# A change to a kernel

A Trainium2 kernel in raw Bass. Each change is traced through the code before it is run; then its result is given, and at the end why.

## The inputs

From the reference program:

~~~python
kernel_name = 'mk_gnn_ffn_d1_gnn_r32_94fe14'
~~~

The reference program's inputs, by name, type and shape:

~~~text
x: float32 [625, 512]
src: int32 [20000]
dst: int32 [20000]
L0_gnn_W: float32 [512, 512]
L0_gnn_b_w: float32 [512]
L0_gnn_a: float32 [1024]
L0_gnn_b_a: float32 []
L0_ffn_Wr: float32 [512, 8]
L0_ffn_br: float32 [8]
L0_ffn_W1: float32 [8, 512, 512]
L0_ffn_b1: float32 [8, 512]
L0_ffn_W2: float32 [8, 512, 512]
L0_ffn_b2: float32 [8, 512]
~~~

## The kernel

This version passes the check below. Parts that the changes do not touch are left out, as marked.

~~~python
from contextlib import ExitStack
import concourse.bass as bass
from concourse import mybir
F32 = mybir.dt.float32
BF16 = mybir.dt.bfloat16
F32R = mybir.dt.float32r
I32 = mybir.dt.int32
U32 = mybir.dt.uint32
ALU = mybir.AluOpType
ACT = mybir.ActivationFunctionType
AX_X = mybir.AxisListType.X
N = 625
D = 512
E = 20000
NE = 8
NB = 5
BP = N // NB
KB = D // 128
EPS = 1e-5
SLOPE = 0.2
MAX_W = 3e38
MIN_DEN = 1e-38
CH = 125
NCH = E // CH
EP = NCH // 2
SW = BP + 1
WC = 114
WINDOWS = [(14, 90)] * 2 + [(6, 106)] * 2 + [(2, 114)] * 8 + [(6, 106)] * 2 + [(14, 90)] * 2
SAME_WINDOW = ((slice(0, 8, 7), 0), (slice(1, 7, 5), 2), (slice(2, 6), 4))
GN = 100
NG = -(-N // GN)
NP = NG * GN
GW = GN * NB
BAT = 10
NBAT = -(-NCH // BAT)
EARLY_AGG = (152,) * NB
BUSY_START = 13
BEFORE_ORDER = 5
EVICT_AT = {3: (0, 1), 9: (2,), 10: (3,), 11: (4,), 12: (5,), 13: (6,)}
SMALL_AFTER = 10
STATS_AT = {1: 2, 2: 3, 4: 4}
W_TURNS = (2, 3, 0, 1)
RB = 8
XW = 112
RING = RB * BAT
OHW = SW + WC
CAP = 128
ROUNDS = -(-N // CAP)
ROW = D + 5
GATE, TOK, MEAN, VAR, RSTD = D, D + 1, D + 2, D + 3, D + 4
HALF = D // 2
BASE_L, SD, SS_HIGH, SS_LOW, LOGIT, ONE = 0, NE, NE + 1, NE + 2, NE + 3, 2 * NE + 3
H0 = ONE + 1
HW0 = H0 + HALF
HXW = HW0 + HALF
AGG0 = NE + 1
NCAT = 3 + NE
FAR = 65536.0
BASE = 4096.0
ROUND = 1.5 * 2.0 ** 23
NO_TOKEN = 1 << 20
SPLIT_FROM = 0
NEAR = 2
WBUF = 4
def window_start(c):
    return c // 32 * (32 * CH * N * NB // E) + c % 32 // 8 * 156 + c % 8 // 2 * 39 + c % 2 * 20 - 48
IDENTITY, BANDS, ONES_B, PADDING, ORDER = range(1, 6)
def gnn_ffn(nc, x, src, dst, w_gnn, b_w, a, b_a, w_r, b_r, w1, b1, w2, b2, out):
    ctx = ExitStack()
    with ctx:
        offset = {}
        def sb(name, shape, dt=F32):
            offset[name] = -(-nc.sbuf_base // 32) * 32
            return ctx.enter_context(nc.sbuf_tensor(name, shape, dt))
        def over(host, skip, name, shape):
            return nc.alloc_sbuf_tensor_at(name, shape, F32R, offset=offset[host] + 4 * skip)
        def sem(name):
            return ctx.enter_context(nc.semaphore(name))
        rows = sb("rows", [BP, NB, ROW])
        xn = sb("xn", [BP, NB, D])
        xnT = sb("xnT", [128, KB, N])
        hx = sb("hx", [BP, NB, HXW])
        wexp_xsT = sb("wexp_xsT", [128, NB * NP])
# ... lines 84 to 96 left out
        bias = wt_fill[0:BP, 2 * 1024 + 128:2 * 1024 + 128 + HXW]
# ... lines 98 to 106 left out
        w1_sb = sb("w1_sb", [128, WBUF, KB, D])
        w2_sb = sb("w2_sb", [128, WBUF, KB, D])
        ring_xs = sb("ring_xs", [128, RING * OHW // 2])
        ring = ring_xs[:, :].bitcast(BF16).rearrange("p (s w) -> p s w", s=RING)
        xs = ring_xs[:, 0:NE * ROW].rearrange("p (e r) -> p e r", e=NE)
        b2_bc = ring_xs[:, NE * ROW:NE * (ROW + D)].rearrange("p (e n) -> p e n", e=NE)
        hot_near = ring_xs[0:BP, NE * (ROW + D):NE * (ROW + D) + NB * NEAR * CAP].rearrange("p (b n) -> p b n", b=NB)
        xs_n, xsT, h1T = (wexp_xsT[:, i * 2 * D:(i + 1) * 2 * D] for i in range(3))
        xs_n = xs_n.rearrange("p (s n) -> p s n", s=2)
        xsT = xsT.rearrange("p (s k n) -> p s k n", s=2, k=KB)
        h1T = h1T.rearrange("p (s k n) -> p s k n", s=2, k=KB)
        w2_hi = [over("xnT", 0, "w2_hi0", [128, KB, D]), over("wg", 0, "w2_hi1", [128, KB, D])]
        h1_hi = over("wt_fill", 0, "h1_hi", [128, 2, KB, CAP])
# ... lines 120 to 138 left out
        lower = sb("lower", [BP, BP], BF16)
        bad = sb("bad", [128, 6])
        bad_limit = sb("bad_limit", [128, 6])
        flags = sb("flags", [1, 2], I32)
        stats = sb("stats", [BP, 2, 6])
        mv = sb("mv", [BP, NB, 2])
        rstd1 = sb("rstd1", [BP, NB])
        vare = sb("vare", [BP, 2, NB])
        std1 = sb("std1", [BP, NB])
        base_l = sb("base_l", [BP, NB, NE])
        minus_half = sb("minus_half", [BP, 1])
        shift1 = sb("shift1", [BP, 2, NB])
        warm = sb("warm", [BP, 1])
# ... lines 152 to 158 left out
        emin = sb("emin", [BP, NB])
        hot = sb("hot", [BP, NB, NE], BF16)
        gate_e = sb("gate_e", [BP, NB, NE])
        gsum = sb("gsum", [BP, NB])
        prod = sb("prod", [BP, NB, NE])
        rank = sb("rank", [BP, NB])
        over = sb("over", [BP, NB])
        under = sb("under", [BP, NB])
        slot_i = sb("slot_i", [BP, NB], I32)
        slot_f = sb("slot_f", [BP, NB])
        novr = sb("novr", [BP, 1])
        xs_dram = nc.dram_tensor("xs_dram", [NE * CAP, ROW], F32, kind="Internal").ap()
        pairs = [ctx.enter_context(nc.psum_tensor(f"pair{i}", [128, 2, 512], F32)) for i in range(4)]
# ... lines 172 to 191 left out
        near_bank = [pb[2], pb[5]]
# ... lines 193 to 223 left out
        var_ready = sem("var_ready")
# ... lines 225 to 252 left out
        x2_ready = sem("x2_ready")
# ... lines 254 to 258 left out
        gates_exp = sem("gates_exp")
# ... lines 260 to 267 left out
        gen_used = sem("gen_used")
        gen_counted = sem("gen_counted")
        gen_wt = sem("gen_wt")
        first_redone = sem("first_redone")
        agg_half = sem("agg_half")
        agg_done = sem("agg_done")
        xn2_ready = sem("xn2_ready")
        hot_near_made = sem("hot_near_made")
        near_placed = [sem(f"near_placed{i}") for i in range(NEAR)]
        over_made = sem("over_made")
        over_summed = sem("over_summed")
        over_flag = sem("over_flag")
        slots_ready = sem("slots_ready")
        slot_f_ready = sem("slot_f_ready")
        rows_scattered = sem("rows_scattered")
# ... lines 283 to 285 left out
        xsT_ready = sem("xsT_ready")
# ... lines 287 to 301 left out
        def rows_of(t, b, w=D):
            return t[b * BP:(b + 1) * BP, 0:w]
        SPLIT = range(SPLIT_FROM, NE)
        HALVES = [(0, 1), (1, 1), (0, 0), (1, 0), (2, 0), (3, 0), (4, 0), (2, 1), (3, 1), (4, 1)]
        def copies(b, t):
            return HALVES.index((b, t)) + 1
        @block.sync
        def _(sp):
            def load_x(b):
                sp.dma_start(rows[0:XW, b, 0:D], x[b * BP:b * BP + XW, :]).then_inc(x_loaded[b], 16)
# ... lines 312 to 328 left out
            def load_weights(r, e):
                n = r * NE + e
                if not (isinstance(n, int) and n < WBUF):
                    sp.wait_ge(l2_done, n - WBUF + 1)
                sp.dma_start(w1_sb[:, e % WBUF, :, :],
                             w1[e].rearrange("(k p) f -> p k f", p=128)).then_inc(w_loaded[e], 16)
                sp.dma_start(w2_sb[:, e % WBUF, :, :],
                             w2[e].rearrange("(k p) f -> p k f", p=128)).then_inc(w_loaded[e], 16)
            def load_slots(r):
                sp.wait_ge(rows_scattered, (r + 1) * (16 * NB))
                for e in (2, 0, 3, 1, *range(4, NE)):
                    sp.dma_start(xs[:, e, :], xs_dram[e * CAP:(e + 1) * CAP, :]).then_inc(xs_loaded[e], 16)
# ... lines 341 to 358 left out
        def _(pool):
            chain = [0]
            def link(ins):
                chain[0] += 1
                ins.then_inc(pool_chain, 1)
                pool.wait_ge(pool_chain, chain[0])
# ... lines 365 to 383 left out
            def inv_std(b):
                pool.wait_ge(var_ready, b + 1)
                nc.gpsimd.tensor_tensor(rstd1[:, b:b + 1], vare[:, 0, b:b + 1], minus_half[:, :], ALU.pow).then_inc(rstd_ready, 1)
            for b in range(3):
                inv_std(b)
            pool.wait_ge(ba_loaded, 16)
            nc.gpsimd.tensor_scalar(ba_part[:, 0:1], ba_bc[:, :], 1.0 - SLOPE, None, ALU.mult)
            nc.gpsimd.tensor_scalar(ba_part[:, 1:2], ba_bc[:, :], SLOPE, None, ALU.mult).then_inc(ba_parts_made, 1)
            for b in range(3, NB):
                inv_std(b)
            nc.gpsimd.memset(zeros_b[:, :], 0.0)
            nc.gpsimd.memset(ones_b[:, :], 1.0).then_inc(consts_made, 1)
            pool.wait_ge(wx_copied, 1)
            nc.gpsimd.memset(wexp[:, :, N:NP], 0.0).then_inc(consts_made, 1)
            pool.wait_ge(br_loaded, 16)
            nc.gpsimd.tensor_scalar(minus_br[:, :], br_bc[:, :], -1.0, None, ALU.mult).then_inc(minus_br_made, 1)
            pool.wait_ge(rstd_ready, NB)
            link(nc.gpsimd.tensor_tensor(std1[:, :], vare[:, 0, :], rstd1[:, :], ALU.mult))
            pool.wait_ge(h_copied, 2 * NB)
            nc.gpsimd.tensor_tensor(base_l[:, :, :], hx[:, :, BASE_L:BASE_L + NE],
                                    std1[:, :].unsqueeze(2).to_broadcast([BP, NB, NE]), ALU.mult).then_inc(base_scaled, 1)
# ... lines 405 to 407 left out
            nc.gpsimd.iota(iota_g[:, :], pattern=[[1, GW]], base=0, channel_multiplier=0,
                           allow_small_or_imprecise_dtypes=True)
            link(nc.gpsimd.memset(lower[:, :], 1.0))
            nc.gpsimd.affine_select(out=lower[:, :], in_=lower[:, :], compare_op=ALU.is_gt, fill=0.0,
                                    base=0, pattern=[[1, BP]], channel_multiplier=-1).then_inc(consts_made, 1)
            def inv_std2(b):
                pool.wait_ge(var_ready, NB + b + 1)
                link(nc.gpsimd.tensor_tensor(rows[:, b, RSTD:RSTD + 1], vare[:, 1, b:b + 1], minus_half[:, :], ALU.pow))
                pool.sem_inc(rstd_ready, 1)
                nc.gpsimd.tensor_scalar(shift1[:, 1, b:b + 1], rows[:, b, MEAN:MEAN + 1], rows[:, b, RSTD:RSTD + 1],
                                        -1.0, ALU.mult, ALU.mult).then_inc(shift_ready, 1)
            slot_bound = pool.to_reg(NE * CAP - 1)
            token_bound = pool.to_reg(N - 1)
            def scatter_rows(r, b):
                pool.wait_ge(slots_ready, r * NB + b + 1)
                pool.sem_inc(pool_gate, 1)
                pool.indirect_dma_start(
                    out=xs_dram, out_offset=bass.IndirectOffsetOnAxis(ap=slot_i[:, b:b + 1].bitcast(U32), axis=0),
                    in_=rows[:, b, :], in_offset=None, bounds_check=slot_bound,
                    oob_is_err=False).then_inc(rows_scattered, 16)
            def scatter_out(r):
                for e in range(NE):
                    pool.wait_ge(y_ready, r * NE + e + 1)
                    pool.sem_inc(pool_gate, 1)
                    pool.indirect_dma_start(
                        out=out, out_offset=bass.IndirectOffsetOnAxis(ap=xs[:, e, TOK:TOK + 1].bitcast(U32), axis=0),
                        in_=xs[:, e, 0:D], in_offset=None, bounds_check=token_bound,
                        oob_is_err=False).then_inc(out_written, 16)
            pool.wait_ge(fill_stored, 16)
            inv_std2(0)
            for b in range(NB):
# ... lines 439 to 441 left out
            scatter_out(0)
            pool.wait_ge(out_written, 16 * NE)
            pool.wait_ge(over_flag, 1)
            more = pool.value_load(flags[0:1, 1:2])
            with pool.If(more != 0):
# ... lines 447 to 453 left out
        def _(act):
# ... lines 455 to 460 left out
            def centre(b):
                act.wait_ge(mean_ready, b + 1)
                nc.scalar.activation(xn[:, b, :], rows[:, b, 0:D], ACT.Identity, bias=mv[:, b, 0:1],
                                     scale=-1.0).then_inc(xn_ready, 1)
            def copy_xnT(b):
                act.wait_ge(xn_turned, b + 1)
                nc.scalar.activation(xnT[:, :, b * BP:(b + 1) * BP],
                                     turn_bank[b % 2][:, 0:KB * BP].rearrange("p (k n) -> p k n", k=KB), ACT.Copy,
                                     scale=-1.0).then_inc(xnT_ready, 1)
            def copy_w_turn(j):
                act.wait_ge(w_turned, j + 1)
                nc.scalar.copy(w_turn[:, W_TURNS[j], :], w_turn_bank[j % 2][:, :]).then_inc(w_turn_copied, 1)
            def fill_bias():
                act.wait_ge(consts_summed, 1)
                act.wait_ge(bias_zeroed, 1)
                act.wait_ge(ba_parts_made, 1)
                for i in range(2):
                    nc.scalar.activation(bias[:, SS_HIGH + i:SS_HIGH + i + 1], const_ps[:, i:i + 1], ACT.Identity,
                                         bias=ba_part[:, i:i + 1])
                nc.scalar.copy(bias[:, LOGIT:LOGIT + NE], const_ps[:, 2:2 + NE]).then_inc(bias_made, 1)
            def copy_wx():
                act.wait_ge(wxT_done, 1)
                nc.scalar.copy(wxT[:, :], wxT_ps).then_inc(wxT_copied, 1)
# ... lines 484 to 513 left out
            for i, (at, q) in enumerate(SAME_WINDOW):
                for t in range(2):
                    rel = key_d[0:CH, 1, :, 0].rearrange("p (g c) -> p g c", g=8)[:, at, :]
                    nc.scalar.activation(outside_k[0:CH, t, :].rearrange("p (g c) -> p g c", g=8)[:, at, :], rel, ACT.Relu,
                                         bias=bad_limit[0:CH, 2 * i + t:2 * i + t + 1], scale=1.0 if t else -1.0,
                                         accum_out=bad[0:CH, 2 * i + t:2 * i + t + 1]).then_inc(bad_made, 1)
            act.wait_ge(consts_made, IDENTITY)
            for k in range(NB):
                act.wait_ge(h_copied, copies(k, 0))
                nc.scalar.activation(diag[:, k, :], ident[0:BP, 0:BP], ACT.Copy,
                                     scale=hx[:, k, SD:SD + 1]).then_inc(diag_ready, 1)
            def exp_leaky(k):
                act.wait_ge(leaky_made, k + 1)
                nc.scalar.activation(wexp[:, k, 0:N], wexp[:, k, 0:N], ACT.Exp,
                                     bias=hx[:, k, SS_LOW:SS_LOW + 1]).then_inc(wexp_ready, 1)
            act.wait_ge(sdst_done, 1)
            nc.scalar.activation(sd_low[:, :], sdst, ACT.Copy, scale=SLOPE).then_inc(sd_ready, 1)
            for k in range(NB):
                exp_leaky(k)
            def high_w2(e):
                act.wait_ge(w_loaded[e], 32)
                if e < 2:
                    act.wait_ge(h_done, 2 * NB)
                else:
                    act.wait_ge(l2_done, e - 1)
                nc.scalar.copy(w2_hi[e % 2][:, :, :], w2_sb[:, e % WBUF, :, :]).then_inc(w2_hi_made, 1)
            high_w2(0)
            high_w2(1)
            def normalise_row(b):
                act.wait_ge(shift_ready, b + 1)
                nc.scalar.activation(xn[:, b, :], rows[:, b, 0:D], ACT.Identity, bias=shift1[:, 1, b:b + 1],
                                     scale=rows[:, b, RSTD:RSTD + 1]).then_inc(xn2_ready, 1)
            def gate(b):
                act.wait_ge(lmin_ready, b + 1)
                nc.scalar.activation(gate_e[:, b, :], lg[:, b, :], ACT.Exp, bias=lmin[:, b:b + 1], scale=-1.0,
                                     accum_out=gsum[:, b:b + 1]).then_inc(gates_exp, 1)
            for b in range(NB):
                normalise_row(b)
                gate(b)
            def round_act(r):
                static = isinstance(r, int)
                def copy_xsT(e):
                    act.wait_ge(xs_turned, r * NE + e + 1)
                    if not (static and e < 2):
                        act.wait_ge(l1_done, r * NE + e - 1)
                    nc.scalar.copy(xsT[:, e % 2, :, :],
                                   xsT_bank[e % 2][:, :].rearrange("p (k n) -> p k n", k=KB)).then_inc(xsT_ready, 1)
                def copy_near(i):
                    act.wait_ge(near_placed[i], 1)
                    nc.scalar.copy(xsT[:, i, :, :],
                                   near_bank[i][:, :].rearrange("p (k n) -> p k n", k=KB)).then_inc(xsT_ready, 1)
                if static:
                    copy_near(0)
                    copy_near(1)
                else:
                    copy_xsT(0)
                for e in range(NE):
                    relu(r, e)
                    if e + 1 < NE and not (static and e + 1 < NEAR):
                        copy_xsT(e + 1)
                    if static and 2 <= e + 1 < NE:
                        high_w2(e + 1)
            def relu(r, e):
                act.wait_ge(l1_half, r * NE + e + 1)
                if not (isinstance(r, int) and e < 2):
                    act.wait_ge(l2_done, r * NE + e - 1)
                for f in range(2):
                    last = nc.scalar.activation(h1T[:, e % 2, f, :], l1_bank[e % 2][0][:, f * CAP:(f + 1) * CAP], ACT.Relu,
                                                bias=b1T[:, e * KB + f:e * KB + f + 1])
                    if isinstance(r, int) and e in SPLIT:
                        last = nc.scalar.activation(h1_hi[:, e % 2, f, :], l1_bank[e % 2][0][:, f * CAP:(f + 1) * CAP],
                                                    ACT.Relu, bias=b1T[:, e * KB + f:e * KB + f + 1])
                last.then_inc(relu_act, 1)
# ... lines 587 to 593 left out
        def _(dve):
            chain = [0]
            def link(ins):
                chain[0] += 1
                ins.then_inc(dve_chain, 1)
                dve.wait_ge(dve_chain, chain[0])
            def make_keys():
                dve.wait_ge(edges_loaded, 2 * 16)
                link(nc.vector.tensor_copy(edge_f[:, :, :, :], edge_i[:, :, :, :]))
                srcf, dstf, hi = edge_f[:, 0, :, :], edge_f[:, 1, :, :], hi_f[:, :, :]
                link(nc.vector.tensor_scalar(hi, srcf, float(BP // 2), 1.0 / BP, ALU.subtract, ALU.mult))
                link(nc.vector.tensor_scalar(hi, hi, ROUND, ROUND, ALU.add, ALU.subtract))
                nc.vector.scalar_tensor_tensor(key_f[:, 0, :, :], hi, -float(BP), srcf, ALU.mult, ALU.add)
                nc.vector.scalar_tensor_tensor(key_f[:, 1, :, :], dstf, float(NB), hi, ALU.mult,
                                               ALU.add).then_inc(keys_made, 1)
            def block_stats(b):
                dve.wait_ge(x_loaded[b], 16)
                link(nc.vector.bn_stats(stats[:, b % 2, :], rows[:, b, 0:D]))
                nc.vector.bn_aggr(mv[:, b, :], stats[:, b % 2, :]).then_inc(mean_ready, 1)
                dve.wait_ge(mean_ready, b + 1)
                nc.vector.tensor_scalar(vare[:, 0, b:b + 1], mv[:, b, 1:2], EPS, None, ALU.add).then_inc(var_ready, 1)
# ... lines 615 to 655 left out
            def weigh(g, ready, ps, done):
                at = bass.ds(g * GN, GN)
                dve.wait_ge(*ready)
                nc.vector.scalar_tensor_tensor(wt[:, :, at], wexp[:, :, at], MAX_W,
                                               ps[0:BP, 0:GW].rearrange("p (n k) -> p k n", k=NB),
                                               ALU.min, ALU.mult).then_inc(done, 1)
            def weigh_band(g):
                weigh(g, (counts_done, g + 1), count_bank[g], wt_done)
            def leaky(k):
                dve.wait_ge(sd_ready, 1)
                nc.vector.scalar_tensor_tensor(wexp[:, k, 0:N], sdst, hx[:, k, SS_HIGH:SS_HIGH + 1], sd_low[:, :],
                                               ALU.add, ALU.max).then_inc(leaky_made, 1)
            def evict_h(i):
                b, t = HALVES[i]
                at = slice(HW0, HXW) if t else slice(0, HW0)
                dve.wait_ge(h_done, i + 1)
                dve.wait_ge(rstd_ready, b + 1)
                if i == 0:
                    dve.wait_ge(bias_loaded, 16)
                elif i == 2:
                    dve.wait_ge(bias_made, 1)
                nc.vector.scalar_tensor_tensor(hx[:, b, at], h_bank[i % 3][0:BP, 0:at.stop - at.start], rstd1[:, b:b + 1],
                                               bias[:, at], ALU.mult, ALU.add).then_inc(h_copied, 1)
# ... lines 679 to 705 left out
            with dve.If(outside != 0):
# ... lines 707 to 710 left out
                with dve.Fori(0, NG) as g:
# ... lines 712 to 716 left out
                    weigh(g, (gen_counted, g + 1), gen_bank, gen_wt)
                    nc.vector.tensor_scalar(keyT[0:CH, 1, :], keyT[0:CH, 1, :], -float(GW), None, ALU.add).then_inc(gen_wt, 1)
                    dve.wait_ge(gen_wt, g * 2 + 3)
                dve.wait_ge(first_redone, NB)
            def invert_den(b):
                link(nc.vector.tensor_scalar(den[:, b % 2, 0:1], agg_pair[b % 2][0:BP, 0, NE:NE + 1], MIN_DEN, None, ALU.max))
                link(nc.vector.reciprocal(den[:, b % 2, 1:2], den[:, b % 2, 0:1]))
            def add_gnn(b):
                pair, rden = agg_pair[b % 2], den[:, b % 2, 1:2]
                if b < NB - 1:
                    dve.wait_ge(agg_done, b + 1)
                    invert_den(b)
                    halves = rows[:, b, 0:D].rearrange("p (t n) -> p t n", t=2)
                    nc.vector.scalar_tensor_tensor(halves, pair[0:BP, :, AGG0:AGG0 + HALF], rden, halves, ALU.mult,
                                                   ALU.add).then_inc(x2_ready, 1)
                    dve.wait_ge(x2_ready, b + 1)
                    link(nc.vector.bn_stats(stats[:, 0, :], rows[:, b, 0:D]))
                    link(nc.vector.bn_aggr(rows[:, b, MEAN:MEAN + 2], stats[:, 0, :]))
                else:
                    dve.wait_ge(agg_half, 1)
                    invert_den(b)
                    for t in range(2):
                        if t:
                            dve.wait_ge(agg_done, NB)
                        half = rows[:, b, t * HALF:(t + 1) * HALF]
                        ins = nc.vector.scalar_tensor_tensor(half, pair[0:BP, t, AGG0:AGG0 + HALF], rden, half, ALU.mult, ALU.add)
                        if t:
                            ins.then_inc(x2_ready, 1)
                            dve.wait_ge(x2_ready, NB)
                        else:
                            link(ins)
                        link(nc.vector.bn_stats(stats[:, t, :], half))
                    link(nc.vector.bn_aggr(rows[:, b, MEAN:MEAN + 2], stats[:, :, :].rearrange("p s c -> p (s c)")))
                nc.vector.tensor_scalar(vare[:, 1, b:b + 1], rows[:, b, VAR:VAR + 1], EPS, None, ALU.add).then_inc(var_ready, 1)
                nc.vector.scalar_tensor_tensor(raw[:, b, :], pair[0:BP, 0, 0:NE], rden, base_l[:, b, :], ALU.mult,
                                               ALU.add).then_inc(raw_ready, 1)
            def choose(b):
                dve.wait_ge(raw_ready, b + 1)
                dve.wait_ge(rstd_ready, NB + b + 1)
                link(nc.vector.scalar_tensor_tensor(lg[:, b, :], raw[:, b, :], rows[:, b, RSTD:RSTD + 1], minus_br[:, :],
                                                    ALU.mult, ALU.add))
                nc.vector.tensor_reduce(lmin[:, b:b + 1], lg[:, b, :], AX_X, ALU.min).then_inc(lmin_ready, 1)
                dve.wait_ge(lmin_ready, b + 1)
                link(nc.vector.scalar_tensor_tensor(cand[:, b, :], lg[:, b, :], lmin[:, b:b + 1], first_slot[:, :],
                                                    ALU.is_equal, ALU.mult))
                link(nc.vector.tensor_reduce(emin[:, b:b + 1], cand[:, b, :], AX_X, ALU.min))
                nc.vector.tensor_scalar(hot[:, b, :], cand[:, b, :], emin[:, b:b + 1], None,
                                        ALU.is_equal).then_inc(hot_ready, 1)
            def place_near(b):
                dve.wait_ge(slot_f_ready, b + 1)
                nc.vector.tensor_scalar(hot_near[:, b, :], iota_g[0:BP, 0:NEAR * CAP], slot_f[:, b:b + 1], None,
                                        ALU.is_equal).then_inc(hot_near_made, 1)
            def find_slot(b):
                dve.wait_ge(gates_exp, b + 1)
                nc.vector.reciprocal(rows[:, b, GATE:GATE + 1], gsum[:, b:b + 1])
                dve.wait_ge(hot_ready, b + 1)
                dve.wait_ge(ranks_done, b + 1)
                link(nc.vector.tensor_tensor_reduce(out=prod[:, b, :], in0=rank_bank[0:BP, b * NE:(b + 1) * NE],
                                                    in1=hot[:, b, :], scale=1.0, scalar=BASE, op0=ALU.mult, op1=ALU.add,
                                                    accum_out=rank[:, b:b + 1]))
                link(nc.vector.tensor_scalar(over[:, b:b + 1], rank[:, b:b + 1], BASE + CAP, FAR, ALU.is_ge, ALU.mult))
                nc.vector.scalar_tensor_tensor(slot_i[:, b:b + 1], rank[:, b:b + 1], emin[:, b:b + 1], over[:, b:b + 1],
                                               ALU.add, ALU.add).then_inc(slots_ready, 1)
                nc.vector.scalar_tensor_tensor(slot_f[:, b:b + 1], rank[:, b:b + 1], emin[:, b:b + 1], over[:, b:b + 1],
                                               ALU.add, ALU.add).then_inc(slot_f_ready, 1)
            def split_w2(e):
                dve.wait_ge(w2_hi_made, e + 1)
                nc.vector.tensor_tensor(w2_lo[:, e % WBUF, :, :], w2_sb[:, e % WBUF, :, :],
                                        w2_hi[e % 2][:, :, :].bitcast(F32), ALU.subtract).then_inc(w2_split, 1)
            dve.wait_ge(consts_made, ORDER)
            dve.wait_ge(minus_br_made, 1)
            dve.wait_ge(base_scaled, 1)
            for b in range(NB):
                add_gnn(b)
                if b >= 1:
                    find_slot(b - 1)
                    place_near(b - 1)
                choose(b)
            find_slot(NB - 1)
            place_near(NB - 1)
            nc.vector.tensor_reduce(novr[:, :], over[:, :], AX_X, ALU.add).then_inc(over_made, 1)
            dve.wait_ge(over_summed, 1)
            nc.vector.tensor_copy(flags[0:1, 1:2], over_sum).then_inc(over_flag, 1)
            def round_dve(r, step):
                static = isinstance(r, int)
                def n(e):
                    return r * NE + e + 1
                def normalise(e):
                    scale_x(e)
                    add_b2(e)
                def scale_x(e):
                    dve.wait_ge(xs_loaded[e], r * 16 + 16)
                    if not (static and e < 2):
                        dve.wait_ge(xs_turned, n(e) - 2)
                    nc.vector.tensor_scalar(xs_n[:, e % 2, :], xs[:, e, 0:D], xs[:, e, MEAN:MEAN + 1],
                                            xs[:, e, RSTD:RSTD + 1], ALU.subtract, ALU.mult).then_inc(xs_n_ready, 1)
                def add_b2(e):
                    dve.wait_ge(xs_loaded[e], r * 16 + 16)
                    dve.wait_ge(xs_n_ready, n(e))
                    nc.vector.scalar_tensor_tensor(xs[:, e, 0:D], b2_bc[:, e, :], xs[:, e, GATE:GATE + 1],
                                                   xs[:, e, 0:D], ALU.mult, ALU.add).then_inc(step, 1)
                def relu(e):
                    dve.wait_ge(l1_done, n(e))
# ... lines 820 to 828 left out
                    if static and e in SPLIT:
                        dve.wait_ge(relu_act, n(e))
                        dve.wait_ge(relu_dve, n(e))
                        nc.vector.tensor_tensor(h1_lo[:, e % 2, :, :], h1T[:, e % 2, :, :],
                                                h1_hi[:, e % 2, :, :].bitcast(F32), ALU.subtract).then_inc(h1_split, 1)
                def finish(e):
                    dve.wait_ge(l2_done, n(e))
                    dve.wait_ge(step, n(e))
                    nc.vector.scalar_tensor_tensor(xs[:, e, 0:D], l2_bank[e % 2][:, :], xs[:, e, GATE:GATE + 1],
                                                   xs[:, e, 0:D], ALU.mult, ALU.add).then_inc(y_ready, 1)
                if static:
                    dve.sem_inc(xs_n_ready, NEAR)
                    split_w2(0)
                else:
                    normalise(0)
                    normalise(1)
                for e in range(NE):
                    relu(e)
                    if static and e == 0:
# ... lines 848 to 865 left out
            with dve.If(more != 0):
                with dve.Fori(1, ROUNDS) as r:
                    dve.wait_ge(rows_scattered, r * (16 * NB))
                    nc.vector.tensor_scalar(rank[:, :], rank[:, :], -float(CAP), None, ALU.add).then_inc(round_chain, 1)
                    dve.wait_ge(round_chain, r * 4 - 3)
                    nc.vector.tensor_scalar(over[:, :], rank[:, :], BASE + CAP, FAR, ALU.is_ge, ALU.mult).then_inc(round_chain, 1)
                    nc.vector.scalar_tensor_tensor(under[:, :], rank[:, :], BASE, emin[:, :], ALU.is_lt,
                                                   ALU.mult).then_inc(round_chain, 1)
# ... lines 874 to 882 left out
        def _(pe):
            def keep_busy(n, bank):
                for _ in range(n):
                    nc.tensor.matmul(bank[:, 0:128], ones_f[:, :], ones_f[:, :], start=True, stop=True,
                                     skip_group_check=True)
# ... lines 888 to 890 left out
            def turn_keys():
                pe.wait_ge(keys_made, 1)
                for s in range(2):
                    for h in range(2):
                        at = s * NCH + h * EP
                        last = nc.tensor.transpose(key_bank[0:CH, at:at + EP], key_f[:, s, h, :], ident[0:EP, 0:EP])
                last.then_inc(keys_turned, 1)
            def turn_x(b):
                pe.wait_ge(xn_ready, b + 1)
                if b >= 2:
                    pe.wait_ge(xnT_ready, b - 1)
                for k in range(KB):
                    last = nc.tensor.transpose(turn_bank[b % 2][:, k * BP:(k + 1) * BP], xn[:, b, k * 128:(k + 1) * 128],
                                               ident[0:BP, 0:BP])
                last.then_inc(xn_turned, 1)
            def turn_columns():
                pe.wait_ge(cols_loaded, 2 * 16)
                nc.tensor.transpose(cols_ps, col_rows[:, :], ident[0:3 * KB, 0:3 * KB]).then_inc(cols_turned, 1)
            def turn_wr():
                pe.wait_ge(wr_loaded, 16)
                for e in range(NE):
                    last = nc.tensor.transpose(wrT_ps[:, e * KB:(e + 1) * KB],
                                               wr_rows[:, :].rearrange("k (p e) -> k e p", e=NE)[:, e, :], ident[0:KB, 0:KB])
                last.then_inc(wr_turned, 1)
            def sum_wr():
                pe.wait_ge(wr_copied, 1)
                for k in range(KB):
                    last = nc.tensor.matmul(wr_ps, ones_f[:, :], wr_sb[:, k, :], start=(k == 0), stop=(k == KB - 1),
                                            skip_group_check=True)
                last.then_inc(wr_summed, 1)
            def turn_b1():
                pe.wait_ge(b1_loaded, 16)
                pe.wait_ge(w_turn_copied, KB)
                nc.tensor.transpose(b1_ps, b1_rows[:, :], ident[0:NE * KB, 0:NE * KB]).then_inc(b1_turned, 1)
            def turn_w(j):
                if j >= 2:
                    pe.wait_ge(w_turn_copied, j - 1)
                elif j == 0:
                    pe.wait_ge(cols_copied, 1)
                at = W_TURNS[j]
                pe.wait_ge(wg_loaded[at // 2], 16)
                for k in range(KB):
                    last = nc.tensor.transpose(w_turn_bank[j % 2][:, k * 128:(k + 1) * 128],
                                               wg[:, k, H0 + at * 128:H0 + (at + 1) * 128], ident[:, :])
                last.then_inc(w_turned, 1)
            def times_columns():
                pe.wait_ge(w_turn_copied, KB)
                pe.wait_ge(cat_made, 1)
                pe.wait_ge(wr_centred, 1)
                pe.wait_ge(keys_copied, 1)
                for j in range(KB):
                    last = nc.tensor.matmul(wxT_ps, cat[:, j, :], w_turn[:, j, :], start=(j == 0), stop=(j == KB - 1))
                last.then_inc(wxT_done, 1)
            def turn_wx():
                pe.wait_ge(wxT_copied, 1)
                pe.wait_ge(bias_made, 1)
                for k in range(KB):
                    last = nc.tensor.transpose(wx_ps[:, k * NCAT:(k + 1) * NCAT], wxT[:, k * 128:(k + 1) * 128],
                                               ident[0:NCAT, 0:NCAT])
                last.then_inc(wx_done, 1)
            def sum_consts():
                pe.wait_ge(cat_b_made, 1)
                pe.wait_ge(w_turn_copied, KB - 1)
                for j in range(KB):
                    last = nc.tensor.matmul(const_ps, ones_f[:, 0:BP], cat_b[:, j, :], start=(j == 0),
                                            stop=(j == KB - 1), skip_group_check=True)
                last.then_inc(consts_summed, 1)
# ... lines 958 to 972 left out
            def test_windows():
                pe.wait_ge(bad_made, 6)
                pe.wait_ge(b1_copied, 1)
                for t in range(6):
                    last = nc.tensor.matmul(bad_sum, ones_f[0:CH, 0:1], bad[0:CH, t:t + 1], start=(t == 0), stop=(t == 5),
                                            skip_group_check=True)
                last.then_inc(bad_summed, 1)
            def repeat_sdst():
                for k in range(NB):
                    pe.wait_ge(diag_ready, k + 1)
                    for c0, c1 in ((k * BP, min((k + 1) * BP, 512)), (512, (k + 1) * BP)):
                        if c0 < c1:
                            last = nc.tensor.matmul(sdst[:, c0:c1], ones_f[0:BP, 0:BP], diag[:, k, c0 - k * BP:c1 - k * BP],
                                                    start=True, stop=True)
                last.then_inc(sdst_done, 1)
            def opens_bank(g):
                if g == 0:
                    pe.wait_ge(wr_centred, 1)
                elif g == 1:
                    pe.wait_ge(wxT_copied, 1)
                elif g == 2:
                    pe.wait_ge(bad_flag, 1)
                elif g < NG - 1:
                    pe.wait_ge(h_copied, len(HALVES))
                elif g == NG - 1:
                    pe.wait_ge(wt_done, 1)
# ... lines 999 to 1034 left out
            def multiply_half(b, k, t):
                to = agg_pair[b % 2][0:BP, 0, 0:AGG0 + HALF] if t == 0 else agg_pair[b % 2][0:BP, 1, AGG0:AGG0 + HALF]
                at = slice(LOGIT, HW0) if t == 0 else slice(HW0, HXW)
                return nc.tensor.matmul(to, wt[:, k, b * BP:(b + 1) * BP], hx[:, k, at], start=(k == 0), stop=(k == NB - 1))
            def multiply(b, k):
                multiply_half(b, k, 0)
                return multiply_half(b, k, 1)
            def count_batch(q):
                for c in range(q * BAT, min((q + 1) * BAT, NCH)):
                    count(c)
                    for i, at in enumerate(EARLY_AGG):
                        if at == c:
                            aggregate(i // NB, i % NB)
# ... lines 1048 to 1088 left out
            with pe.If(outside != 0):
                pe.wait_ge(wt_done, NG)
                with pe.Fori(0, NG) as g:
# ... lines 1092 to 1094 left out
                    with pe.Fori(0, NCH) as c:
                        pe.wait_ge(gen_made, g * NCH + c + 1)
                        nc.tensor.matmul(gen_bank[0:SW, 0:GW], gen_a[0:CH, :], gen_b[0:CH, :], start=False, stop=False,
                                         skip_group_check=True).then_inc(gen_used, 1)
                    nc.tensor.matmul(gen_bank[:, :], zeros_b[:, 0:128], zeros_b[:, :], start=False, stop=True,
                                     skip_group_check=True).then_inc(gen_counted, 1)
                pe.wait_ge(gen_wt, NG * 2 + 1)
                for k in range(NB):
                    multiply(0, k).then_inc(first_redone, 1)
            def order(b):
                pe.wait_ge(hot_ready, b + 1)
                if b >= 1:
                    pe.wait_ge(slots_ready, b)
                to = rank_bank[0:BP, b * NE:(b + 1) * NE]
                for t in range(b):
                    nc.tensor.matmul(to, ones_b[0:BP, 0:BP], hot[:, t, :], start=(t == 0), stop=False)
                nc.tensor.matmul(to, lower[:, :], hot[:, b, :], start=(b == 0), stop=True).then_inc(ranks_done, 1)
            pe.wait_ge(consts_made, ORDER)
            for b in range(NB - 1):
# ... lines 1114 to 1121 left out
            for t in range(2):
                for k in range(NB):
                    if (t, k) == (0, 2):
                        order(NB - 3)
                    last = multiply_half(NB - 1, k, t)
                last.then_inc(agg_half if t == 0 else agg_done, 1)
            order(NB - 2)
            def place(b, i):
                pe.wait_ge(hot_near_made, b + 1)
                pe.wait_ge(xn2_ready, b + 1)
                for k in range(KB):
                    last = nc.tensor.matmul(near_bank[i][:, k * CAP:(k + 1) * CAP], xn[:, b, k * 128:(k + 1) * 128],
                                            hot_near[:, b, i * CAP:(i + 1) * CAP], start=(b == 0 and k == 0),
                                            stop=(b == NB - 1), skip_group_check=True)
                if b == NB - 1:
                    last.then_inc(near_placed[i], 1)
            for b, i in [(b, i) for b in range(NB - 1) for i in range(NEAR)]:
                if (b, i) == (BEFORE_ORDER // NEAR, BEFORE_ORDER % NEAR):
                    order(NB - 1)
                place(b, i)
            for i in range(NEAR):
                place(NB - 1, i)
            pe.wait_ge(over_made, 1)
            nc.tensor.matmul(over_sum, novr[:, :], ones_f[0:BP, 0:1], start=True, stop=True).then_inc(over_summed, 1)
            def round_pe(r):
                static = isinstance(r, int)
                def n(e):
                    return r * NE + e + 1
                def turn(e):
                    pe.wait_ge(xs_n_ready, n(e))
                    if not (static and e < 2):
                        pe.wait_ge(xsT_ready, n(e) - 2)
                    for k in range(KB):
                        last = nc.tensor.transpose(xsT_bank[e % 2][:, k * CAP:(k + 1) * CAP],
                                                   xs_n[:, e % 2, k * 128:(k + 1) * 128], ident[:, :])
                    last.then_inc(xs_turned, 1)
                def layer1(e):
                    pe.wait_ge(xsT_ready, n(e))
                    pe.wait_ge(w_loaded[e], r * 32 + 32)
                    if not (static and e < 2):
                        pe.wait_ge(relu_act, n(e) - 2)
                        pe.wait_ge(relu_dve, n(e) - 2)
                    for f in range(KB):
                        to = l1_bank[e % 2][f // 2][:, (f % 2) * CAP:(f % 2 + 1) * CAP]
                        for k in range(KB):
                            last = nc.tensor.matmul(to,
                                                    w1_sb[:, e % WBUF, k, f * 128:(f + 1) * 128], xsT[:, e % 2, k, :],
                                                    start=(k == 0), stop=(k == KB - 1))
                        if f == 1:
                            last.then_inc(l1_half, 1)
                    last.then_inc(l1_done, 1)
                def layer2(e, between=None):
                    pe.wait_ge(relu_act, n(e))
                    pe.wait_ge(relu_dve, n(e))
# ... lines 1176 to 1213 left out
_INS = ['x', 'src', 'dst', 'L0_gnn_W', 'L0_gnn_b_w', 'L0_gnn_a', 'L0_gnn_b_a', 'L0_ffn_Wr', 'L0_ffn_br', 'L0_ffn_W1',
        'L0_ffn_b1', 'L0_ffn_W2', 'L0_ffn_b2']
def kernel(**inputs):
# ... lines 1217 to 1222 left out
    for name in _INS:
# ... lines 1224 to 1227 left out
        args.append(nc.dram_tensor(f"in_{name}_dram", a.shape, _mybir.dt.from_np(a.dtype), kind="ExternalInput").ap())
    args.append(nc.dram_tensor("out_0_dram", (N, D), _mybir.dt.float32, kind="ExternalOutput").ap())
# ... lines 1230 to 1233 left out
~~~

## The check

Each version is built for the chip and then run in the instruction-level simulator with its race detector on. The run must end, and the outputs must be finite and agree with the reference within bounds. A version can fail by a data race, a semaphore race, a deadlock, NaN or inf, wrong values, a read of memory that it has not written, or a refusal by the build. The simulator fills memory that was never written with NaN and refuses most reads of bytes that still belong to an earlier tile. The race detector takes semaphore waits and drains, with what follows from them, as order. Queue order serves between TensorE's matmuls and transposes, except in the row-tile case below; on another engine it does not order a compute instruction's write after an earlier compute instruction's read, whatever the distance. It also counts as data races, when nothing orders them, two engines on one PSUM bank and 32-partition quadrant, reads included; two matmuls from different row tiles of one tiling mode into one bank and quadrant; and two Pool instructions in which different Q7 cores both read or both write the same 16 partitions, the cores being counted from each operand's start partition. A wait on an engine's compute instruction covers its earlier compute instructions. Most reads of SBUF or PSUM bytes last written under another tensor's name are refused, padding included.

## Change 1, to the kernel above

~~~diff
--- before.py
+++ after.py
@@ -35,7 +35,6 @@
 NBAT = -(-NCH // BAT)
 EARLY_AGG = (152,) * NB
 BUSY_START = 13
-BEFORE_ORDER = 5
 EVICT_AT = {3: (0, 1), 9: (2,), 10: (3,), 11: (4,), 12: (5,), 13: (6,)}
 SMALL_AFTER = 10
 STATS_AT = {1: 2, 2: 3, 4: 4}
@@ -110,7 +109,9 @@
         ring = ring_xs[:, :].bitcast(BF16).rearrange("p (s w) -> p s w", s=RING)
         xs = ring_xs[:, 0:NE * ROW].rearrange("p (e r) -> p e r", e=NE)
         b2_bc = ring_xs[:, NE * ROW:NE * (ROW + D)].rearrange("p (e n) -> p e n", e=NE)
-        hot_near = ring_xs[0:BP, NE * (ROW + D):NE * (ROW + D) + NB * NEAR * CAP].rearrange("p (b n) -> p b n", b=NB)
+        hot_near = over("ring_xs", NE * (ROW + D), "hot_near", [BP, NB, NEAR * CAP])
+        xn_hi = over("wexp_xsT", 0, "xn_hi", [BP, NB, D])
+        xn_lo = over("xn", 0, "xn_lo", [BP, NB, D])
         xs_n, xsT, h1T = (wexp_xsT[:, i * 2 * D:(i + 1) * 2 * D] for i in range(3))
         xs_n = xs_n.rearrange("p (s n) -> p s n", s=2)
         xsT = xsT.rearrange("p (s k n) -> p s k n", s=2, k=KB)
@@ -142,6 +143,7 @@
         flags = sb("flags", [1, 2], I32)
         stats = sb("stats", [BP, 2, 6])
         mv = sb("mv", [BP, NB, 2])
+        sums = sb("sums", [BP, NB])
         rstd1 = sb("rstd1", [BP, NB])
         vare = sb("vare", [BP, 2, NB])
         std1 = sb("std1", [BP, NB])
@@ -271,9 +273,13 @@
         first_redone = sem("first_redone")
         agg_half = sem("agg_half")
         agg_done = sem("agg_done")
+        mean2_ready = sem("mean2_ready")
+        squares2_ready = sem("squares2_ready")
         xn2_ready = sem("xn2_ready")
+        xn_hi_ready = sem("xn_hi_ready")
+        xn_lo_ready = sem("xn_lo_ready")
         hot_near_made = sem("hot_near_made")
-        near_placed = [sem(f"near_placed{i}") for i in range(NEAR)]
+        near_placed = [sem(f"near_placed{i}") for i in range(2)]
         over_made = sem("over_made")
         over_summed = sem("over_summed")
         over_flag = sem("over_flag")
@@ -411,7 +417,11 @@
             nc.gpsimd.affine_select(out=lower[:, :], in_=lower[:, :], compare_op=ALU.is_gt, fill=0.0,
                                     base=0, pattern=[[1, BP]], channel_multiplier=-1).then_inc(consts_made, 1)
             def inv_std2(b):
-                pool.wait_ge(var_ready, NB + b + 1)
+                if b < NB - 1:
+                    pool.wait_ge(squares2_ready, b + 1)
+                    link(nc.gpsimd.tensor_scalar(vare[:, 1, b:b + 1], rows[:, b, VAR:VAR + 1], 1.0 / D, EPS, ALU.mult, ALU.add))
+                else:
+                    pool.wait_ge(var_ready, NB + 1)
                 link(nc.gpsimd.tensor_tensor(rows[:, b, RSTD:RSTD + 1], vare[:, 1, b:b + 1], minus_half[:, :], ALU.pow))
                 pool.sem_inc(rstd_ready, 1)
                 nc.gpsimd.tensor_scalar(shift1[:, 1, b:b + 1], rows[:, b, MEAN:MEAN + 1], rows[:, b, RSTD:RSTD + 1],
@@ -539,6 +549,13 @@
                 nc.scalar.copy(w2_hi[e % 2][:, :, :], w2_sb[:, e % WBUF, :, :]).then_inc(w2_hi_made, 1)
             high_w2(0)
             high_w2(1)
+            def squares_of_row(b):
+                act.wait_ge(mean2_ready, b + 1)
+                nc.scalar.activation(xn[:, b, :], rows[:, b, 0:D], ACT.Square, bias=rows[:, b, MEAN:MEAN + 1], scale=-1.0,
+                                     accum_out=rows[:, b, VAR:VAR + 1]).then_inc(squares2_ready, 1)
+            def high_row(b):
+                act.wait_ge(xn2_ready, b + 1)
+                nc.scalar.copy(xn_hi[:, b, :], xn[:, b, :]).then_inc(xn_hi_ready, 1)
             def normalise_row(b):
                 act.wait_ge(shift_ready, b + 1)
                 nc.scalar.activation(xn[:, b, :], rows[:, b, 0:D], ACT.Identity, bias=shift1[:, 1, b:b + 1],
@@ -548,7 +565,10 @@
                 nc.scalar.activation(gate_e[:, b, :], lg[:, b, :], ACT.Exp, bias=lmin[:, b:b + 1], scale=-1.0,
                                      accum_out=gsum[:, b:b + 1]).then_inc(gates_exp, 1)
             for b in range(NB):
+                if b < NB - 1:
+                    squares_of_row(b)
                 normalise_row(b)
+                high_row(b)
                 gate(b)
             def round_act(r):
                 static = isinstance(r, int)
@@ -558,13 +578,12 @@
                         act.wait_ge(l1_done, r * NE + e - 1)
                     nc.scalar.copy(xsT[:, e % 2, :, :],
                                    xsT_bank[e % 2][:, :].rearrange("p (k n) -> p k n", k=KB)).then_inc(xsT_ready, 1)
-                def copy_near(i):
-                    act.wait_ge(near_placed[i], 1)
-                    nc.scalar.copy(xsT[:, i, :, :],
-                                   near_bank[i][:, :].rearrange("p (k n) -> p k n", k=KB)).then_inc(xsT_ready, 1)
+                def copy_near():
+                    act.wait_ge(near_placed[0], 1)
+                    nc.scalar.copy(xsT[:, :, 0:2, :], near_bank[0][:, :].rearrange("p (k s n) -> p s k n", k=2, s=2)).then_inc(
+                        xsT_ready, 1)
                 if static:
-                    copy_near(0)
-                    copy_near(1)
+                    copy_near()
                 else:
                     copy_xsT(0)
                 for e in range(NE):
@@ -728,10 +747,10 @@
                     invert_den(b)
                     halves = rows[:, b, 0:D].rearrange("p (t n) -> p t n", t=2)
                     nc.vector.scalar_tensor_tensor(halves, pair[0:BP, :, AGG0:AGG0 + HALF], rden, halves, ALU.mult,
-                                                   ALU.add).then_inc(x2_ready, 1)
+                                                   ALU.add, accum_out=sums[:, b:b + 1]).then_inc(x2_ready, 1)
                     dve.wait_ge(x2_ready, b + 1)
-                    link(nc.vector.bn_stats(stats[:, 0, :], rows[:, b, 0:D]))
-                    link(nc.vector.bn_aggr(rows[:, b, MEAN:MEAN + 2], stats[:, 0, :]))
+                    nc.vector.tensor_scalar(rows[:, b, MEAN:MEAN + 1], sums[:, b:b + 1], 1.0 / D, None,
+                                            ALU.mult).then_inc(mean2_ready, 1)
                 else:
                     dve.wait_ge(agg_half, 1)
                     invert_den(b)
@@ -747,7 +766,8 @@
                             link(ins)
                         link(nc.vector.bn_stats(stats[:, t, :], half))
                     link(nc.vector.bn_aggr(rows[:, b, MEAN:MEAN + 2], stats[:, :, :].rearrange("p s c -> p (s c)")))
-                nc.vector.tensor_scalar(vare[:, 1, b:b + 1], rows[:, b, VAR:VAR + 1], EPS, None, ALU.add).then_inc(var_ready, 1)
+                    nc.vector.tensor_scalar(vare[:, 1, b:b + 1], rows[:, b, VAR:VAR + 1], EPS, None,
+                                            ALU.add).then_inc(var_ready, 1)
                 nc.vector.scalar_tensor_tensor(raw[:, b, :], pair[0:BP, 0, 0:NE], rden, base_l[:, b, :], ALU.mult,
                                                ALU.add).then_inc(raw_ready, 1)
             def choose(b):
@@ -766,19 +786,23 @@
                 dve.wait_ge(slot_f_ready, b + 1)
                 nc.vector.tensor_scalar(hot_near[:, b, :], iota_g[0:BP, 0:NEAR * CAP], slot_f[:, b:b + 1], None,
                                         ALU.is_equal).then_inc(hot_near_made, 1)
+            def low_row(b):
+                dve.wait_ge(xn_hi_ready, b + 1)
+                nc.vector.tensor_tensor(xn_lo[:, b, :], xn[:, b, :], xn_hi[:, b, :].bitcast(F32),
+                                        ALU.subtract).then_inc(xn_lo_ready, 1)
             def find_slot(b):
-                dve.wait_ge(gates_exp, b + 1)
-                nc.vector.reciprocal(rows[:, b, GATE:GATE + 1], gsum[:, b:b + 1])
                 dve.wait_ge(hot_ready, b + 1)
                 dve.wait_ge(ranks_done, b + 1)
                 link(nc.vector.tensor_tensor_reduce(out=prod[:, b, :], in0=rank_bank[0:BP, b * NE:(b + 1) * NE],
                                                     in1=hot[:, b, :], scale=1.0, scalar=BASE, op0=ALU.mult, op1=ALU.add,
                                                     accum_out=rank[:, b:b + 1]))
                 link(nc.vector.tensor_scalar(over[:, b:b + 1], rank[:, b:b + 1], BASE + CAP, FAR, ALU.is_ge, ALU.mult))
+                nc.vector.scalar_tensor_tensor(slot_f[:, b:b + 1], rank[:, b:b + 1], emin[:, b:b + 1], over[:, b:b + 1],
+                                               ALU.add, ALU.add).then_inc(slot_f_ready, 1)
+                dve.wait_ge(gates_exp, b + 1)
+                nc.vector.reciprocal(rows[:, b, GATE:GATE + 1], gsum[:, b:b + 1])
                 nc.vector.scalar_tensor_tensor(slot_i[:, b:b + 1], rank[:, b:b + 1], emin[:, b:b + 1], over[:, b:b + 1],
                                                ALU.add, ALU.add).then_inc(slots_ready, 1)
-                nc.vector.scalar_tensor_tensor(slot_f[:, b:b + 1], rank[:, b:b + 1], emin[:, b:b + 1], over[:, b:b + 1],
-                                               ALU.add, ALU.add).then_inc(slot_f_ready, 1)
             def split_w2(e):
                 dve.wait_ge(w2_hi_made, e + 1)
                 nc.vector.tensor_tensor(w2_lo[:, e % WBUF, :, :], w2_sb[:, e % WBUF, :, :],
@@ -787,11 +811,14 @@
             dve.wait_ge(minus_br_made, 1)
             dve.wait_ge(base_scaled, 1)
             for b in range(NB):
+                if b >= 1:
+                    low_row(b - 1)
                 add_gnn(b)
                 if b >= 1:
                     find_slot(b - 1)
                     place_near(b - 1)
                 choose(b)
+            low_row(NB - 1)
             find_slot(NB - 1)
             place_near(NB - 1)
             nc.vector.tensor_reduce(novr[:, :], over[:, :], AX_X, ALU.add).then_inc(over_made, 1)
@@ -838,6 +865,9 @@
                                                    xs[:, e, 0:D], ALU.mult, ALU.add).then_inc(y_ready, 1)
                 if static:
                     dve.sem_inc(xs_n_ready, NEAR)
+                    dve.wait_ge(near_placed[1], 1)
+                    nc.vector.tensor_copy(xsT[:, :, 2:4, :],
+                                          near_bank[1][:, :].rearrange("p (k s n) -> p s k n", k=2, s=2)).then_inc(xsT_ready, 1)
                     split_w2(0)
                 else:
                     normalise(0)
@@ -1126,21 +1156,21 @@
                     last = multiply_half(NB - 1, k, t)
                 last.then_inc(agg_half if t == 0 else agg_done, 1)
             order(NB - 2)
-            def place(b, i):
+            def place(b):
                 pe.wait_ge(hot_near_made, b + 1)
-                pe.wait_ge(xn2_ready, b + 1)
+                pe.wait_ge(xn_lo_ready, b + 1)
                 for k in range(KB):
-                    last = nc.tensor.matmul(near_bank[i][:, k * CAP:(k + 1) * CAP], xn[:, b, k * 128:(k + 1) * 128],
-                                            hot_near[:, b, i * CAP:(i + 1) * CAP], start=(b == 0 and k == 0),
+                    to = near_bank[k // 2][:, k % 2 * NEAR * CAP:(k % 2 + 1) * NEAR * CAP]
+                    nc.tensor.matmul(to, xn_hi[:, b, k * 128:(k + 1) * 128], hot_near[:, b, :], start=(b == 0 and k % 2 == 0),
+                                     stop=False, skip_group_check=True)
+                    last = nc.tensor.matmul(to, xn_lo[:, b, k * 128:(k + 1) * 128], hot_near[:, b, :], start=False,
                                             stop=(b == NB - 1), skip_group_check=True)
-                if b == NB - 1:
-                    last.then_inc(near_placed[i], 1)
-            for b, i in [(b, i) for b in range(NB - 1) for i in range(NEAR)]:
-                if (b, i) == (BEFORE_ORDER // NEAR, BEFORE_ORDER % NEAR):
-                    order(NB - 1)
-                place(b, i)
-            for i in range(NEAR):
-                place(NB - 1, i)
+                    if b == NB - 1 and k % 2 == 1:
+                        last.then_inc(near_placed[k // 2], 1)
+            for b in range(NB - 1):
+                place(b)
+            order(NB - 1)
+            place(NB - 1)
             pe.wait_ge(over_made, 1)
             nc.tensor.matmul(over_sum, novr[:, :], ones_f[0:BP, 0:1], start=True, stop=True).then_inc(over_summed, 1)
             def round_pe(r):
@@ -1156,7 +1186,7 @@
                                                    xs_n[:, e % 2, k * 128:(k + 1) * 128], ident[:, :])
                     last.then_inc(xs_turned, 1)
                 def layer1(e):
-                    pe.wait_ge(xsT_ready, n(e))
+                    pe.wait_ge(xsT_ready, max(n(e), NEAR) if static else n(e))
                     pe.wait_ge(w_loaded[e], r * 32 + 32)
                     if not (static and e < 2):
                         pe.wait_ge(relu_act, n(e) - 2)
~~~

### Trace

1. Inventory of the diff, in order.
- `BEFORE_ORDER` is removed.
- `hot_near` becomes an F32R tensor over `ring_xs`; `xn_hi` is placed over `wexp_xsT`, `xn_lo` over `xn`.
- `sums` and the semaphores `mean2_ready`, `squares2_ready`, `xn_hi_ready`, `xn_lo_ready` are added.
- Pool `inv_std2` forms `vare` for b<4.
- ACT gains `squares_of_row` and `high_row`; `copy_near` handles bank 0 only.
- DVE takes an `accum_out` sum and a mean instead of bn_stats, and gains `low_row`; `find_slot` is reordered; a copy of `near_bank[1]` is added.
- PE `place(b)` does hi and lo matmuls over 256 columns, `order(NB - 1)` moves after `place(3)`, and `layer1` waits `max(n(e), NEAR)`.

2. Helper and extents. Is `over` still the function at its new calls? The tensor `over = sb("over", ...)` is assigned later, so yes. `ring_xs` has 80*240/2 = 9600 words; `hot_near` starts at 8*(517+512) = 8232 and ends at 8232+1280 = 9512. Byte skip 32928 is a multiple of 32. `xn_hi` needs 2560 words of the 3500 in `wexp_xsT`. `xn_lo` has exactly the shape of `xn`. Growth is `sums`, 20 bytes per partition.

3. Names. `hot_near`, `xn_hi` and `xn_lo` are each written and read under their own names. `xn[:, b, :]` is read by `high_row(b)` and as `in0` of `low_row(b)`, whose output replaces it as `xn_lo`; only row b changes, and the later squares and normalise writes go to other rows. `xsT` (words 1024 to 2048) is rewritten on 128 partitions before `layer1` reads it, the ACT and DVE parts together covering all k. `b2_bc` stops at 8232. No printed read sees bytes of a foreign name.

4. Mean and variance, b=0. DVE's STT writes `rows` and `sums`, increments `x2_ready`, waits 1, then writes MEAN and raises `mean2_ready` to 1. ACT waits 1, squares mean minus x into `xn[:, 0, :]` and puts the sum in VAR. Pool waits `squares2_ready` 1, computes VAR/512+EPS through `link`, then pow through `link`, and then shift. ACT `normalise_row(0)` overwrites `xn[:, 0, :]` only after `shift_ready` 1, which follows the squares. Old PE reads of `xn` precede `agg_done`, which DVE waited for. b=2 repeats with count 3. For b=4, `var_ready` has 5 from `block_stats` and one more, meeting `NB + 1` = 6; bn_aggr still gives mean and variance. The values are the same quantities up to rounding. All these operands are in SBUF, legal for Pool; the accumulator sums both halves of the 3-D output.

5. Does anything still need the old VAR? `scatter_rows` carries it in the row, but `scale_x` uses MEAN and RSTD only. It is harmless.

6. `find_slot`. Could Pool scatter a row without its gate? The reciprocal now stands between `slot_f` and `slot_i`, but `slots_ready` is on `slot_i`, later than the reciprocal, so its wait covers GATE. `rank` and `over` are linked before either slot. In the round loop, the rewrite of `rank` waits on `rows_scattered`, which follows `slots_ready` 5 and hence both reads.

7. Cycle search. DVE at b=1 begins with `low_row(0)`, needing `xn_hi_ready` 1; ACT reaches `high_row(0)` before `gate(0)`, needing Pool's shift 1 and DVE's mean 1, already given. `choose(1)` needs Pool's `inv_std2(1)`, hence `squares_of_row(1)`, which stands behind `gate(0)` and so needs `lmin_ready` 1 from `choose(0)`: done. A middle trip, b=3, needs `lmin_ready` 3 and has it. Pool's loop is partly left out; a `scatter_rows(0, b)` between two `inv_std2` calls would need `slots_ready` b+1, which comes before `choose(b+1)`, so neither order closes a cycle.

8. PE with the moved order. `place(3)` needs `xn_lo_ready` 4 and `hot_near_made` 4. DVE makes both in iteration b=4 before `choose(4)`, with `find_slot(3)` needing `ranks_done` 4 from `order(3)`, which precedes `place(0)`. Then `order(4)` gets `hot_ready` 5 and `slots_ready` 4. DVE's `low_row(4)` and `find_slot(4)` follow, and `place(4)` is fed. No cycle.

9. PSUM accumulation. At b=0, k=0 has start=True on bank `pb[2]` columns 0:256 and clears the bank's bits; its lo matmul adds. At k=1, columns 256:512 have clear bits, so hi overwrites and sets them, and lo adds. k=2 and 3 do the same in `pb[5]`. The Trainium skill's PSUM page allows this: one first matmul per bank, with disjoint columns. From b=1 on everything adds. Each output is 256 fp32 within one bank. Both operands of each matmul are F32R, written as F32R by ACT or DVE; hi plus lo keeps the precision.

10. Near copies. Bank layout is (k, slot, n) with k=2, s=2; the view `p s k n` goes to `xsT[:, :, 0:2, :]` and `2:4`, shapes matching. `near_placed[0]` comes at k=1 of b=4. Does ACT then overwrite an `xn_hi` still to be read? Its words are 1024 to 1280 and 1536 to 1792, rows 2 and 3; PE's remaining reads are row 4 at words 2304 to 2560. Disjoint. DVE waits `near_placed[1]`, after all the place matmuls. ACT reads `pb[2]` while PE or DVE uses `pb[5]`: different banks.

11. Reuse of overlays. `xn_hi` first overwrites `wexp`; its last readers are `weigh` on DVE, before the mean that ACT waited for. `xs_n` slot 0 is written by DVE's `scale_x(2)` after its `near_placed[1]` wait. `h1T` overlaps row 4, but ACT's relu waits for `l1_half` and DVE's for `l1_done`, both after the place matmuls.

12. `xsT_ready` now has two incrementers, ACT and DVE. Could a wait for 1 be met by either? `layer1(0)` waits max(1,2) = 2, needing both. `turn(2)` waits 1; where it stands in `round_pe` is left out. It also waits `xs_n_ready` 3, whose third increment is `scale_x(2)`, after DVE's copy. If it follows `layer1(0)`, the wait for 2 already orders both. ACT's third increment needs `xs_turned` 3 from `turn(2)` and `l1_done` 1, hence both copies. Static total is 2+6 = 8, as rounds from 1 expect. The printed lines show no race.

13. Weighing. No fault follows from the printed lines. The riskiest accesses are the two-engine fill of `xsT` over `xn_hi`, closed by `pe.wait_ge(xsT_ready, max(n(e), NEAR) if static else n(e))` and the two `near_placed` waits. Residual doubt lies in the unseen position of `turn(2)`. The forecast is a pass.

Verdict before the run: it passes the check (chance of passing: 82 in 100).

### Result

The version passed the check. It also gave the right result on a Trainium2 chip.

## Why change 1 passed

A near version read memory that it had not written, or went out of bounds:

~~~text
RuntimeError: Attempt to read data for sbuf tensor rows (id: 6) accessed memory that's partially uninitialized
~~~

From that version to this one:

~~~diff
--- before.py
+++ after.py
@@ -144,5 +144,5 @@
         stats = sb("stats", [BP, 2, 6])
         mv = sb("mv", [BP, NB, 2])
-        sums = sb("sums", [BP, 2, NB])
+        sums = sb("sums", [BP, NB])
         rstd1 = sb("rstd1", [BP, NB])
         vare = sb("vare", [BP, 2, NB])
@@ -420,5 +420,5 @@
                 if b < NB - 1:
                     pool.wait_ge(squares2_ready, b + 1)
-                    link(nc.gpsimd.tensor_scalar(vare[:, 1, b:b + 1], sums[:, 1, b:b + 1], 1.0 / D, EPS, ALU.mult, ALU.add))
+                    link(nc.gpsimd.tensor_scalar(vare[:, 1, b:b + 1], rows[:, b, VAR:VAR + 1], 1.0 / D, EPS, ALU.mult, ALU.add))
                 else:
                     pool.wait_ge(var_ready, NB + 1)
@@ -553,5 +553,5 @@
                 act.wait_ge(mean2_ready, b + 1)
                 nc.scalar.activation(xn[:, b, :], rows[:, b, 0:D], ACT.Square, bias=rows[:, b, MEAN:MEAN + 1], scale=-1.0,
-                                     accum_out=sums[:, 1, b:b + 1]).then_inc(squares2_ready, 1)
+                                     accum_out=rows[:, b, VAR:VAR + 1]).then_inc(squares2_ready, 1)
             def high_row(b):
                 act.wait_ge(xn2_ready, b + 1)
@@ -748,7 +748,7 @@
                     halves = rows[:, b, 0:D].rearrange("p (t n) -> p t n", t=2)
                     nc.vector.scalar_tensor_tensor(halves, pair[0:BP, :, AGG0:AGG0 + HALF], rden, halves, ALU.mult,
-                                                   ALU.add, accum_out=sums[:, 0, b:b + 1]).then_inc(x2_ready, 1)
+                                                   ALU.add, accum_out=sums[:, b:b + 1]).then_inc(x2_ready, 1)
                     dve.wait_ge(x2_ready, b + 1)
-                    nc.vector.tensor_scalar(rows[:, b, MEAN:MEAN + 1], sums[:, 0, b:b + 1], 1.0 / D, None,
+                    nc.vector.tensor_scalar(rows[:, b, MEAN:MEAN + 1], sums[:, b:b + 1], 1.0 / D, None,
                                             ALU.mult).then_inc(mean2_ready, 1)
                 else:
~~~

The weak place is the VAR column of `rows` for blocks 0 to 3. The change removes `bn_aggr(rows[:, b, MEAN:MEAN + 2], ...)` from their branch, which wrote MEAN and VAR together; the new mean instruction writes MEAN only. Yet `scatter_rows` still sends `in_=rows[:, b, :]`, all 517 columns. The deciding rule, from the check and the message, is that every byte that a DMA such as this scatter reads from SBUF must have been written, even if its value is unused.

The line that keeps it right is `accum_out=rows[:, b, VAR:VAR + 1]` in `squares_of_row`. Order holds too: the scatter waits for `slots_ready`, whose `slot_i` follows `dve.wait_ge(gates_exp, b + 1)`, and `gate(b)` follows the squares on ACT.

The near version put that sum into `sums[:, 1, b:b + 1]`, where Pool read it correctly, and left VAR unwritten. Its message, `sbuf tensor rows` being `partially uninitialized`, fits; the reader is likely the scatter, since the message names no instruction. On a chip the near version was not run. In the printed lines the stale column would only be carried along, as `scale_x` uses MEAN and RSTD.

The trace in hindsight. The forecast was right, but the closest risk was only half examined. Step 4 records that ACT "puts the sum in VAR", and step 5 sees that `scatter_rows` "carries it in the row". Step 5 then asks only whether the value matters, not whether the bytes are written, which is what the near version got wrong. One wording in step 12 is off: what it calls "ACT's third increment" is the third of `xsT_ready` but only ACT's second, since `copy_near` makes one and DVE makes the other; the order it draws from this still holds. Step 12 rests partly on left-out lines: the place of `turn(2)`, and how `xs_turned` reaches 3 when static slots 0 and 1 are not turned. Step 7 rests on the left-out Pool loop. The pass settles both doubts for the simulator; the chip run shows a right result but not the absence of a race.

To carry over. When a statistics instruction that wrote two adjacent columns is replaced by one that writes a single column, check that every column of a row later moved whole by a DMA still has a writer ordered before it, used or not.
